# A change to a kernel

A Trainium2 kernel in raw Bass for eight cores. Each change is traced through the code before it is run; then its result is given, and at the end why.

## The inputs

The reference program's inputs, by name, type and shape, before any split over the cores:

~~~text
x: float32 [16, 128, 1024]
ctx_4096: float32 [16, 128, 1024]
L0_xattn_Wq: float32 [1024, 1024]
L0_xattn_bq: float32 [1024]
L0_xattn_Wk: float32 [1024, 256]
L0_xattn_bk: float32 [256]
L0_xattn_Wv: float32 [1024, 256]
L0_xattn_bv: float32 [256]
L0_xattn_Wo: float32 [1024, 1024]
L0_xattn_bo: float32 [1024]
L0_ffn_kernel: bool [1024, 1024]
L0_ffn_scale: float32 []
~~~

## The kernel

This version passes the check below. Parts that the changes do not touch are left out, as marked.

~~~python
import concourse.bass as bass
from concourse import mybir
F32 = mybir.dt.float32
F32R = mybir.dt.float32r
F16 = mybir.dt.float16
ALU = mybir.AluOpType
ACT = mybir.ActivationFunctionType
AX = mybir.AxisListType.X
N_CORES = 8
N_BATCH = 16
NB = N_BATCH // N_CORES
P = 128
D = 1024
KC = D // P
TOK = NB * P
HD = 32
NKV = 8
G = 4
U4 = P // HD
J = NKV // U4
KV = NKV * HD
HI, LO = 0, 1
TERMS = ((HI, HI), (HI, LO), (LO, HI))
EPS = 1e-5
SOFTMAX_SCALE = float(HD) ** -0.5
P_EXC = 0.8
N_EXC = round(D * P_EXC)
INHIBIT = -4.0
FFN_UP = 256.0
HALF = D // 2
KVX = TOK + 2 * KV
AHEAD = 3
RAW = 6
PR = 4
N_COLS = J * G + J + KV + 1
KB = 1024
WQ_PAIRS = KC // 2
KVX_CUT = TOK + KV
C_BK, C_BV, C_SCALE = J * G, J * G + J, J * G + J + KV
WQ0_AFTER = (6, 7, 7, 7)
def raw_order():
    order = []
    for k in range(KC):
        order += [("kvx", k, 0, KVX_CUT), ("kvx", k, KVX_CUT, KVX)] if k == 0 else [("kvx", k, 0, KVX)]
        order += [("wq", 0, pair) for pair in range(WQ_PAIRS) if WQ0_AFTER[pair] == k]
    order += [("wq", 1, pair) for pair in range(WQ_PAIRS)] + [("wo", k) for k in range(KC)]
    return order
RAW_CHUNKS = raw_order()
C_WQ1 = RAW_CHUNKS.index(("wq", 1, 0))
C_WO = RAW_CHUNKS.index(("wo", 0))
GROUPS = tuple((b, j) for j in range(J) for b in range(NB))
UNITS = tuple((b, j, g) for b, j in GROUPS for g in range(G))
N_UNIT = len(UNITS)
FFN_COLS = (((0, HALF), (HALF, D)), ((0, HALF), (HALF, D - P), (D - P, D)))
FFN_FIRST = (0, len(FFN_COLS[0]))
N_WARM = 24
SP_STEPS = (
    ("load_x", 0), ("load_raw", 0), ("load_raw", 1), ("load_raw", 2), ("load_raw", 3), ("load_raw", 4),
    ("load_raw", 5), ("load_x", 1), ("load_raw", 6), ("load_raw", 7), ("load_raw", 9), ("load_cols",),
    ("load_raw", 8), ("load_raw", 10), ("load_raw", 11), ("load_raw", 12), ("load_raw", 13), ("load_raw", 14),
    ("load_raw", 15), ("load_raw", 16), ("load_raw", 17), ("load_raw", 18), ("load_bo",), ("load_raw", 19),
    ("load_raw", 20), ("load_raw", 21), ("load_raw", 22), ("load_raw", 23), ("load_raw", 24), ("load_x2", 0),
    ("load_x2", 1), ("store", 0, 0), ("store", 0, 1), ("store", 1, 0), ("store", 1, 1), ("store", 1, 2),)
POOL_STEPS = (
    ("inv_std", 0), ("split_lo", 4, 0, 1), ("split_lo", 5, 0, 1), ("inv_std", 1), ("split_lo", 9, 0, 1),
    ("split_lo", 8, 0, 2), ("scale_consts",), ("split_lo", 12, 1, 2), ("split_lo", 13, 0, 2),
    ("split_lo", 14, 0, 1), ("split_lo", 15, 1, 2), ("split_lo", 16, 0, 1), ("normalise", 0),
    ("split_lo", 18, 0, 2), ("normalise", 1), ("split_lo", 18, 1, 2), ("normalise", 2), ("normalise", 3),
    ("normalise", 4), ("normalise", 5), ("split_lo", 17, 1, 2), ("normalise", 6), ("split_lo", 19, 1, 2),
    ("load_ffn",), ("normalise", 7), ("normalise", 8), ("split_lo", 20, 0, 2), ("normalise", 9),
    ("normalise", 10), ("split_lo", 20, 1, 2), ("split_lo", 21, 0, 2), ("normalise", 11), ("normalise", 12),
    ("normalise", 13), ("split_lo", 23, 1, 2), ("normalise", 14), ("normalise", 15), ("split_lo", 24, 0, 2),
    ("add_bo", 0), ("split_lo", 24, 1, 2), ("add_bo", 1), ("inv_std", 2), ("inv_std", 3),)
ACT_STEPS = (
    ("split_hi", 0), ("split_hi", 1), ("split_hi", 2), ("split_hi", 3), ("split_hi", 4), ("split_hi", 5),
    ("split_hi", 6), ("split_hi", 7), ("xt_out", 0), ("split_hi", 9), ("split_hi", 8), ("xt_out", 1),
    ("split_hi", 10), ("k_out", 0), ("split_hi", 12), ("split_hi", 11), ("k_out", 1), ("split_hi", 13),
    ("split_hi", 14), ("split_hi", 15), ("q_out", 0, 0), ("q_out", 0, 1), ("split_hi", 16), ("q_out", 0, 2),
    ("split_hi", 17), ("q_out", 0, 3), ("split_hi", 18), ("exps", 0), ("exps", 1), ("q_out", 1, 0), ("exps", 2),
    ("q_out", 1, 1), ("split_hi", 20), ("exps", 3), ("exps", 4), ("exps", 5), ("exps", 6), ("split_hi", 19),
    ("q_out", 1, 2), ("exps", 7), ("y_out", 0), ("exps", 8), ("q_out", 1, 3), ("split_hi", 21), ("pt_out", 5),
    ("exps", 9), ("exps", 10), ("exps", 11), ("exps", 12), ("y_out", 1), ("split_hi", 24), ("exps", 13),
    ("exps", 14), ("split_hi", 22), ("split_hi", 23), ("y_out", 2), ("exps", 15), ("pt_out", 14),
    ("pt_out", 15), ("y_out", 3), ("x2t_out", 0), ("x2t_out", 1),)
DVE_STEPS = (
    ("x_stats", 0), ("split_lo", 0, 0, 1), ("split_lo", 1, 0, 1), ("split_lo", 2, 0, 1), ("x_norm", 0),
    ("split_lo", 3, 0, 1), ("x_stats", 1), ("split_lo", 6, 0, 1), ("split_lo", 7, 0, 1), ("x_norm", 1),
    ("xt_out", 0), ("xt_out", 1), ("split_lo", 8, 1, 2), ("split_lo", 10, 1, 2), ("split_lo", 10, 0, 2),
    ("k_copy", 0), ("split_lo", 11, 0, 2), ("split_lo", 12, 0, 2), ("split_lo", 11, 1, 2),
    ("split_lo", 13, 1, 2), ("k_out", 0), ("q_out", 0, 0), ("k_out", 1), ("q_out", 0, 1),
    ("split_lo", 15, 0, 2), ("v_out", 0), ("q_out", 0, 2), ("row_max", 0), ("v_out", 1), ("q_out", 0, 3),
    ("row_max", 1), ("row_max", 2), ("recip", 0), ("q_out", 1, 0), ("k_copy", 1), ("recip", 1), ("row_max", 3),
    ("q_out", 1, 1), ("pt_out", 0), ("recip", 2), ("row_max", 4), ("row_max", 5), ("recip", 3), ("row_max", 6),
    ("pt_out", 1), ("recip", 4), ("pt_out", 2), ("recip", 5), ("split_lo", 17, 0, 2), ("pt_out", 3),
    ("recip", 6), ("row_max", 7), ("pt_out", 4), ("row_max", 8), ("recip", 7), ("q_out", 1, 2), ("y_out", 0),
    ("split_lo", 19, 0, 2), ("q_out", 1, 3), ("recip", 8), ("row_max", 9), ("row_max", 10), ("pt_out", 6),
    ("row_max", 11), ("recip", 9), ("pt_out", 7), ("recip", 10), ("row_max", 12), ("row_max", 13),
    ("recip", 11), ("pt_out", 8), ("recip", 12), ("row_max", 14), ("pt_out", 9), ("y_out", 1), ("pt_out", 10),
    ("recip", 13), ("split_lo", 21, 1, 2), ("pt_out", 11), ("row_max", 15), ("recip", 14),
    ("split_lo", 22, 1, 2), ("split_lo", 22, 0, 2), ("pt_out", 12), ("y_out", 2), ("recip", 15),
    ("split_lo", 23, 0, 2), ("pt_out", 13), ("x2_out", 0, 0), ("y_out", 3), ("x2_out", 0, 1), ("x2_stats", 0),
    ("x2_norm", 0), ("x2t_out", 0), ("x2_out", 1, 0), ("x2_out", 1, 1), ("x2_stats", 1), ("ffn_out", 0, 0),
    ("x2_norm", 1), ("x2t_out", 1), ("ffn_out", 0, 1), ("ffn_out", 1, 0), ("ffn_out", 1, 1), ("ffn_out", 1, 2),)
PE_STEPS = (
    ("kv_chunk", 0), ("kv_chunk", 1), ("transpose_x", 0), ("kv_chunk", 2), ("kv_chunk", 3), ("kv_chunk", 4),
    ("kv_chunk", 5), ("kv_chunk", 6), ("transpose_x", 1), ("kv_chunk", 7), ("q_steps", 0, 0, 0, 1),
    ("q_steps", 0, 2, 0, 1), ("q_steps", 0, 1, 0, 1), ("q_steps", 0, 0, 1, 2), ("q_steps", 0, 2, 1, 2),
    ("q_steps", 0, 3, 0, 1), ("q_steps", 0, 2, 2, 3), ("q_steps", 0, 0, 2, 3), ("q_steps", 0, 3, 1, 2),
    ("q_steps", 0, 2, 3, 4), ("q_steps", 0, 1, 1, 2), ("q_steps", 0, 3, 2, 3), ("q_steps", 0, 1, 2, 3),
# ... lines 110 to 132 left out
def nth(table, *step):
    at = table.index(step)
    return sum(other[0] == step[0] for other in table[:at + 1])
PT_BY_ACT = tuple(step[1] for step in ACT_STEPS if step[0] == "pt_out")
def wait(engine, semaphore, count):
    if count > 0:
        engine.wait_ge(semaphore, count)
def attention_ffn(nc, kvx, x, wq, cols, wo, bo, ffn_w, out):
    base = (nc.sbuf_base + 31) // 32 * 32
    R_KVX = base
    R_WQ0 = R_KVX + KC * 2 * KVX * 4
    R_WQ1 = R_WQ0 + 32 * KB
    R_XT = R_WQ1 + 32 * KB
    R_QY = R_XT + 16 * KB
    R_KPK = R_QY + 16 * KB
    R_X = R_KPK + 16 * KB
    R_PT = R_X + 8 * KB
    R_RAW = R_PT + 8 * KB
    R_END = R_RAW + RAW * 4 * KB
    def at(name, shape, dtype, offset):
        return nc.alloc_sbuf_tensor_at(name, shape, dtype, offset=offset)
    cursor = [R_END]
    def const(name, shape, dtype):
        size = 4
        for s in shape[1:]:
            size *= s
        t = at(name, shape, dtype, cursor[0])
        cursor[0] += (size + 31) // 32 * 32
        return t
# ... lines 162 to 164 left out
    qy = at("qy", [P, J, G, 2, TOK], F32R, R_QY)
    kpk = [at(f"kpk{j}", [P, NB, 2, 2, 2, P], F32R, R_KPK + j * 8 * KB) for j in range(J)]
# ... lines 167 to 171 left out
    WO_A = 5
# ... lines 173 to 180 left out
    ident = const("ident", [P, P], F32)
    cols_s = const("cols_s", [P, N_COLS], F32)
# ... lines 183 to 187 left out
    ve = const("ve", [P, 1], F32)
    rstd = [const(f"rstd{i}", [P, 1], F32) for i in range(2)]
    bq_d = const("bq_d", [P, J * G], F32)
    rstd_q = [const(f"rstd_q{i}", [P, 1], F32) for i in range(2)]
    rstd_inh = [const(f"rstd_inh{i}", [P, 1], F32) for i in range(2)]
    nb = [const(f"nb{i}", [P, U4], F32) for i in range(AHEAD)]
    sums = [const(f"sums{i}", [P, U4], F32) for i in range(2)]
    rsum = [const(f"rsum{i}", [P, U4], F32) for i in range(2)]
    assert cursor[0] <= nc.sbuf_usable_end, (cursor[0], nc.sbuf_usable_end)
    bank = [nc.alloc_psum_tensor(f"bank{i}", [P, HALF], F32) for i in range(8)]
    k_bank, v_bank, x_t = bank[0:2], bank[2:4], bank[6:8]
    q_bank = [bank[4:8], [bank[4], bank[5], bank[4], bank[5]]]
    score, prob_t, y_bank = bank[0:3], [bank[3], bank[6]], bank[7]
# ... lines 201 to 203 left out
    def sem(name):
        return nc.alloc_semaphore(name)
    kvx_loaded = [sem(f"kvx_loaded{i}") for i in range(KC + 1)]
    raw_loaded = [sem(f"raw_loaded{i}") for i in range(RAW)]
    x_loaded = [sem(f"x_loaded{b}") for b in range(NB)]
    x2_loaded = [sem(f"x2_loaded{b}") for b in range(NB)]
    out_stored = [sem(f"out_stored{b}") for b in range(NB)]
    const_loaded, bo_loaded, ffn_loaded = sem("const_loaded"), sem("bo_loaded"), sem("ffn_loaded")
    const_made, k_zeroed = sem("const_made"), sem("k_zeroed")
    raw_hi, raw_lo_dve, raw_lo_pool = sem("raw_hi"), sem("raw_lo_dve"), sem("raw_lo_pool")
    kv_done, k_hi, k_ready, v_ready = sem("kv_done"), sem("k_hi"), sem("k_ready"), sem("v_ready")
    k_low = sem("k_low")
    ln_stat, ln_var, ln_ve, ln_rstd, ln_scale = (
        sem("ln_stat"), sem("ln_var"), sem("ln_ve"), sem("ln_rstd"), sem("ln_scale"))
    xn_ready, xt_done, xt_hi, xt_ready = sem("xn_ready"), sem("xt_done"), sem("xt_hi"), sem("xt_ready")
    q_done, q_hi, q_ready = sem("q_done"), sem("q_hi"), sem("q_ready")
    qk_done, neg_max_ready = sem("qk_done"), sem("neg_max_ready")
    exp_done, rsum_ready, prob_ready = sem("exp_done"), sem("rsum_ready"), sem("prob_ready")
    tp_done, pv_done = sem("tp_done"), sem("pv_done")
    pt_ready_dve, pt_ready_act = sem("pt_ready_dve"), sem("pt_ready_act")
    y_hi, y_ready = sem("y_hi"), sem("y_ready")
    xbo_ready, o_done, x2_ready = sem("xbo_ready"), sem("o_done"), sem("x2_ready")
    xn2_ready, x2t_done, x2t_hi, x2t_ready = (
        sem("xn2_ready"), sem("x2t_done"), sem("x2t_hi"), sem("x2t_ready"))
    ffn_done, out_ready = sem("ffn_done"), sem("out_ready")
    N_CONST_MADE = 6
    def raw_part(i, part):
        chunk = RAW_CHUNKS[i]
        if chunk[0] == "kvx":
            _, k, c0, c1 = chunk
            return kvx_s[:, k, part, c0:c1], kvx_raw[k][:, c0:c1]
        slot = raw[slot_use(i) % RAW]
        if chunk[0] == "wq":
            _, j, pair = chunk
            return wq_s[j][:, pair, part, :, :].rearrange("p k c -> p (k c)"), slot[:, :]
        return wo_part(chunk[1], part), slot[:, :]
    def slot_use(i):
        return sum(c[0] != "kvx" for c in RAW_CHUNKS[:i])
    def kvx_count(i):
        return sum(c[0] == "kvx" for c in RAW_CHUNKS[:i])
    def slot_chunk(u):
        return [i for i, c in enumerate(RAW_CHUNKS) if c[0] != "kvx"][u]
    def wo_part(k, part):
        return wo_a[:, k, part, :] if k < WO_A else wo_b[:, k - WO_A, part, :]
    def lo_count(table, i, part):
        pieces = [step for step in table if step[0] == "split_lo"]
        return max((n + 1 for n, (_, chunk, h, halves) in enumerate(pieces)
                    if chunk == i and (part is None or halves == 1 or h == part)), default=0)
    def wait_split(engine, *chunks, part=None):
        wait(engine, raw_lo_pool, max(lo_count(POOL_STEPS, i, part) for i in chunks))
        wait(engine, raw_lo_dve, max(lo_count(DVE_STEPS, i, part) for i in chunks))
    def wait_pt(engine, units):
        by_act = sum(n < units for n in PT_BY_ACT)
        wait(engine, pt_ready_dve, units - by_act)
        wait(engine, pt_ready_act, by_act)
    def half(tile):
        return slice(tile * 2 * HD, (tile + 1) * 2 * HD), slice((1 - tile) * 2 * HD, (2 - tile) * 2 * HD)
    def k_block(u, j, part):
        return kpk[j][u * HD:(u + 1) * HD, :, u // 2, part, u % 2, :]
    def q_count(j, g):
        return j * G + g + 1
    block = nc.Block()
    with block:
        @block.sync
        def _(sp):
            def load_x(b):
                sp.dma_start(x_raw[b][:, :], x[b * P:(b + 1) * P, :]).then_inc(x_loaded[b], 16)
            def load_cols():
                sp.dma_start(cols_s[:, :], cols).then_inc(const_loaded, 16)
            def load_raw(i):
                if RAW_CHUNKS[i][0] == "kvx":
                    _, k, c0, c1 = RAW_CHUNKS[i]
                    sp.dma_start(kvx_raw[k][:, c0:c1], kvx[k, :, c0:c1]).then_inc(kvx_loaded[kvx_count(i)], 16)
                else:
                    u = slot_use(i)
                    if u >= RAW:
                        wait_split(sp, slot_chunk(u - RAW))
                    src = wq[RAW_CHUNKS[i][1], RAW_CHUNKS[i][2]] if i < C_WO else wo[RAW_CHUNKS[i][1]]
                    sp.dma_start(raw[u % RAW][:, :], src).then_inc(raw_loaded[u % RAW], 16)
            def load_bo():
                sp.wait_ge(q_done, G)
                sp.dma_start(bo_s[:, :], bo.partition_broadcast(P)).then_inc(bo_loaded, 16)
            def load_x2(b):
                sp.wait_ge(q_done, J * G)
                sp.dma_start(x2[b][:, :], x[b * P:(b + 1) * P, :]).then_inc(x2_loaded[b], 16)
            def store(b, i):
                c0, c1 = FFN_COLS[b][i]
                sp.wait_ge(out_ready, FFN_FIRST[b] + i + 1)
                sp.dma_start(out[b * P:(b + 1) * P, c0:c1], x2[b][:, c0:c1]).then_inc(out_stored[b], 16)
            for step, *i in SP_STEPS:
                if step == "load_x":
                    load_x(*i)
                elif step == "load_cols":
                    load_cols()
                elif step == "load_raw":
                    load_raw(*i)
                elif step == "load_bo":
                    load_bo()
                elif step == "load_x2":
                    load_x2(*i)
                elif step == "store":
                    store(*i)
            for b in range(NB):
                sp.wait_ge(out_stored[b], len(FFN_COLS[b]) * 16)
        @block.gpsimd
        def _(pool):
            pool.memset(ident[:, :], 0.0).then_inc(const_made, 1)
            pool.memset(minus_half[:, :], -0.5).then_inc(const_made, 1)
            pool.memset(eps_s[:, :], EPS).then_inc(const_made, 1)
            pool.wait_ge(const_made, 3)
            pool.affine_select(out=ident[:, :], in_=ident[:, :], compare_op=ALU.not_equal, fill=1.0,
                               base=0, pattern=[[-1, P]], channel_multiplier=1).then_inc(const_made, 1)
            for j in range(J):
                pool.memset(kpk[j][:, :, :, :, :, :].rearrange("p b t h s k -> p (b t h s k)").bitcast(F32),
                            0.0).then_inc(k_zeroed, 1)
            def inv_std(i):
                b = i % NB
                pool.wait_ge(ln_var, i + 1)
                pool.tensor_tensor(ve[:, :], mv[b][:, 1:2], eps_s[:, :], ALU.add).then_inc(ln_ve, 1)
                pool.wait_ge(ln_ve, i + 1)
                pool.tensor_tensor(rstd[b][:, :], ve[:, :], minus_half[:, :], ALU.pow).then_inc(ln_rstd, 1)
                pool.wait_ge(ln_rstd, i + 1)
                pool.tensor_scalar((rstd_q if i < NB else rstd_inh)[b][:, :], rstd[b][:, :],
                                   SOFTMAX_SCALE if i < NB else INHIBIT, None, ALU.mult).then_inc(ln_scale, 1)
            def split_lo(i, h, halves):
                lo, whole = raw_part(i, LO)
                hi, _ = raw_part(i, HI)
                width = whole.shape[1] // halves
                cols = slice(h * width, (h + 1) * width)
                pool.wait_ge(raw_hi, nth(ACT_STEPS, "split_hi", i))
                pool.tensor_tensor(lo[:, cols], whole[:, cols], hi[:, cols].bitcast(F32),
                                   ALU.subtract).then_inc(raw_lo_pool, 1)
            def scale_consts():
                pool.wait_ge(const_loaded, 16)
                pool.tensor_scalar(scale_d[:, :], cols_s[:, C_SCALE:C_SCALE + 1], 1.0 / FFN_UP, None,
                                   ALU.mult).then_inc(const_made, 1)
                pool.tensor_scalar(bq_d[:, :], cols_s[:, 0:J * G], SOFTMAX_SCALE, None,
                                   ALU.mult).then_inc(const_made, 1)
            def normalise(n):
                pool.wait_ge(rsum_ready, n + 1)
                pool.tensor_tensor(pr[n % PR][:, :, :], pr[n % PR][:, :, :],
                                   rsum[n % 2][:, :].unsqueeze(2).broadcast_to([P, U4, P]),
                                   ALU.mult).then_inc(prob_ready, 1)
            def add_bo(b):
                pool.wait_ge(bo_loaded, 16)
                pool.wait_ge(x2_loaded[b], 16)
                pool.tensor_tensor(x2[b][:, :], x2[b][:, :], bo_s[:, :], ALU.add).then_inc(xbo_ready, 1)
            def load_ffn():
                pool.wait_ge(q_done, J * G)
                pool.dma_start(ffn_s[:, :, :], ffn_w.rearrange("(k p) n -> p k n", p=P)).then_inc(ffn_loaded, 16)
            for step, *i in POOL_STEPS:
                if step == "split_lo":
                    split_lo(*i)
                elif step == "inv_std":
                    inv_std(*i)
                elif step == "scale_consts":
                    scale_consts()
                elif step == "normalise":
                    normalise(*i)
                elif step == "load_ffn":
                    load_ffn()
                elif step == "add_bo":
                    add_bo(*i)
        @block.scalar
        def _(act):
            def split_hi(i):
                if RAW_CHUNKS[i][0] == "kvx":
                    act.wait_ge(kvx_loaded[kvx_count(i)], 16)
                else:
                    u = slot_use(i)
                    act.wait_ge(raw_loaded[u % RAW], 16 * (u // RAW + 1))
                if i == C_WQ1:
                    wait_split(act, *[c for c in range(C_WQ1) if RAW_CHUNKS[c][0] == "kvx"])
                if i == C_WO:
                    act.wait_ge(kv_done, J + NB)
                if i == C_WO + WO_A:
                    act.wait_ge(q_done, G)
                hi, whole = raw_part(i, HI)
                act.activation(hi, whole, ACT.Copy).then_inc(raw_hi, 1)
            def xt_out(b):
                for r in range(2):
                    act.wait_ge(xt_done, 2 * b + r + 1)
                    act.activation(xt[:, 4 * r:4 * r + 4, HI, b * P:(b + 1) * P],
                                   x_t[r][:, :].rearrange("p (k t) -> p k t", k=4), ACT.Copy).then_inc(xt_hi, 1)
            def k_out(j):
                act.wait_ge(kv_done, j + 1)
                act.wait_ge(k_zeroed, j + 1)
                act.wait_ge(const_loaded, 16)
                for u in range(U4):
                    rows = slice(u * HD, (u + 1) * HD)
                    act.activation(k_block(u, j, HI), k_bank[j][rows, 0:TOK].rearrange("p (b k) -> p b k", b=NB),
                                   ACT.Identity, bias=cols_s[rows, C_BK + j:C_BK + j + 1]).then_inc(k_hi, 1)
            def q_out(j, g):
                act.wait_ge(q_done, q_count(j, g))
                act.wait_ge(const_made, N_CONST_MADE)
                m = j * G + g
                act.activation(qy[:, j, g, :, :], q_bank[j][g][:, 0:TOK].unsqueeze(1).broadcast_to([P, 2, TOK]),
                               ACT.Identity, bias=bq_d[:, m:m + 1]).then_inc(q_hi, 1)
            def exps(n):
                act.wait_ge(neg_max_ready, n + 1)
                wait(act, tp_done, n - PR + 1)
                wait(act, rsum_ready, n - 1)
                for u in range(U4):
                    last = act.activation(pr[n % PR][:, u, :], score[n % AHEAD][:, u * P:(u + 1) * P], ACT.Exp,
                                          bias=nb[n % AHEAD][:, u:u + 1],
                                          accum_out=sums[n % 2][:, u:u + 1])
                last.then_inc(exp_done, 1)
            def y_out(grp):
                b, j = GROUPS[grp]
                act.wait_ge(pv_done, grp + 1)
                act.activation(qy[:, j, :, HI, b * P:(b + 1) * P],
                               y_bank[:, :].rearrange("p (g q) -> p g q", g=G), ACT.Copy).then_inc(y_hi, 1)
            def pt_out(n):
                act.wait_ge(tp_done, n + 1)
                wait(act, pv_done, n // G - 1)
                act.activation(pt[n // G % 2][:, :, n % G, :], prob_t[n % 2][:, :].rearrange("p (u q) -> p u q", u=U4),
                               ACT.Copy).then_inc(pt_ready_act, 1)
            def x2t_out(b):
                for r in range(2):
                    act.wait_ge(x2t_done, 2 * b + r + 1)
                    act.activation(xnt[b][:, HI, 4 * r:4 * r + 4, :],
                                   x2t_bank[b][r][:, :].rearrange("p (k t) -> p k t", k=4), ACT.Copy,
                                   scale=FFN_UP).then_inc(x2t_hi, 1)
# ... lines 427 to 444 left out
        def _(dve):
            def split_lo(i, h, halves):
                lo, whole = raw_part(i, LO)
                hi, _ = raw_part(i, HI)
                width = whole.shape[1] // halves
                cols = slice(h * width, (h + 1) * width)
                dve.wait_ge(raw_hi, nth(ACT_STEPS, "split_hi", i))
                dve.tensor_tensor(lo[:, cols], whole[:, cols], hi[:, cols].bitcast(F32),
                                  ALU.subtract).then_inc(raw_lo_dve, 1)
            def ln_stats(i, src, h):
                if h == 0:
                    wait(dve, ln_var, i)
                dve.bn_stats(st[:, h, :], src[:, h * HALF:(h + 1) * HALF]).then_inc(ln_stat, 1)
            def ln_aggregate(i):
                dve.wait_ge(ln_stat, 2 * i + 2)
                dve.bn_aggr(mv[i % NB][:, :], st[:, :, :].rearrange("p a b -> p (a b)")).then_inc(ln_var, 1)
            def x_stats(b):
                dve.wait_ge(x_loaded[b], 16)
                for h in range(2):
                    ln_stats(b, x_raw[b], h)
                ln_aggregate(b)
            def x_norm(b):
                dve.wait_ge(ln_scale, b + 1)
                dve.tensor_scalar(x_raw[b][:, :], x_raw[b][:, :], mv[b][:, 0:1], rstd_q[b][:, 0:1],
                                  ALU.subtract, ALU.mult).then_inc(xn_ready, 1)
            def xt_out(b):
                for r in range(2):
                    dve.wait_ge(xt_hi, 2 * b + r + 1)
                    dst = xt[:, 4 * r:4 * r + 4, :, b * P:(b + 1) * P]
                    dve.tensor_tensor(dst[:, :, LO, :], x_t[r][:, :].rearrange("p (k t) -> p k t", k=4),
                                      dst[:, :, HI, :].bitcast(F32), ALU.subtract).then_inc(xt_ready, 1)
            def k_out(j):
                dve.wait_ge(const_loaded, 16)
                for u in range(U4):
                    rows = slice(u * HD, (u + 1) * HD)
                    dve.wait_ge(k_hi, U4 * j + u + 1)
                    dve.scalar_tensor_tensor(
                        out=k_block(u, j, LO), in0=k_bank[j][rows, 0:TOK].rearrange("p (b k) -> p b k", b=NB),
                        scalar=cols_s[rows, C_BK + j:C_BK + j + 1], in1=k_block(u, j, HI).bitcast(F32),
                        op0=ALU.add, op1=ALU.subtract).then_inc(k_low, 1)
            def k_copy(j):
                dve.wait_ge(k_hi, U4 * (j + 1))
                for tile in range(2):
                    own, other = half(tile)
                    last = dve.tensor_copy(
                        kpk[j][other, :, tile, HI, :, :].rearrange("p b s k -> p b (s k)"),
                        kpk[j][own, :, tile, HI, :, :].rearrange("p b s k -> p b (s k)"))
                last.then_inc(k_ready, 1)
            def v_out(b):
                dve.wait_ge(const_loaded, 16)
                dve.wait_ge(kv_done, J + b + 1)
                dve.tensor_tensor(v_s[:, b, :], v_bank[b][:, 0:KV], cols_s[:, C_BV:C_BV + KV],
                                  ALU.add).then_inc(v_ready, 1)
            def q_out(j, g):
                dve.wait_ge(q_hi, q_count(j, g))
                m = j * G + g
                for tile in range(2):
                    own, other = half(tile)
                    last = dve.scalar_tensor_tensor(
                        out=qy[other, j, g, tile, :], in0=q_bank[j][g][own, 0:TOK], scalar=bq_d[own, m:m + 1],
                        in1=qy[own, j, g, tile, :].bitcast(F32), op0=ALU.add, op1=ALU.subtract)
                last.then_inc(q_ready, 1)
            def row_max(n):
                dve.wait_ge(qk_done, n + 1)
                dve.tensor_reduce(nb[n % AHEAD][:, :], score[n % AHEAD][:, :].rearrange("p (u k) -> p u k", u=U4),
                                  AX, ALU.max, negate=True).then_inc(neg_max_ready, 1)
            def recip(n):
                dve.wait_ge(exp_done, n + 1)
                wait(dve, prob_ready, n - 1)
                dve.reciprocal(rsum[n % 2][:, :], sums[n % 2][:, :]).then_inc(rsum_ready, 1)
            def pt_out(n):
                dve.wait_ge(tp_done, n + 1)
                wait(dve, pv_done, n // G - 1)
                dve.tensor_copy(pt[n // G % 2][:, :, n % G, :],
                                prob_t[n % 2][:, :].rearrange("p (u q) -> p u q", u=U4)).then_inc(pt_ready_dve, 1)
            def y_out(grp):
                b, j = GROUPS[grp]
                dve.wait_ge(y_hi, grp + 1)
                dst = qy[:, j, :, :, b * P:(b + 1) * P]
                dve.tensor_tensor(dst[:, :, LO, :], y_bank[:, :].rearrange("p (g q) -> p g q", g=G),
                                  dst[:, :, HI, :].bitcast(F32), ALU.subtract).then_inc(y_ready, 1)
            def x2_out(b, h):
                dve.wait_ge(o_done, 2 * b + h + 1)
                dve.wait_ge(xbo_ready, b + 1)
                cols = slice(h * HALF, (h + 1) * HALF)
                dve.tensor_tensor(x2[b][:, cols], o_bank[b][h][:, :], x2[b][:, cols],
                                  ALU.add).then_inc(x2_ready, 1)
                dve.wait_ge(x2_ready, 2 * b + h + 1)
                ln_stats(NB + b, x2[b], h)
            def x2_stats(b):
                ln_aggregate(NB + b)
            def x2_norm(b):
                dve.wait_ge(ln_scale, NB + b + 1)
                dve.tensor_scalar(xn2[b][:, 0:N_EXC], x2[b][:, 0:N_EXC], mv[b][:, 0:1], rstd[b][:, 0:1],
                                  ALU.subtract, ALU.mult)
                dve.tensor_scalar(xn2[b][:, N_EXC:D], x2[b][:, N_EXC:D], mv[b][:, 0:1], rstd_inh[b][:, 0:1],
                                  ALU.subtract, ALU.mult).then_inc(xn2_ready, 1)
            def x2t_out(b):
                for r in range(2):
                    dve.wait_ge(x2t_hi, 2 * b + r + 1)
                    dve.scalar_tensor_tensor(
                        out=xnt[b][:, LO, 4 * r:4 * r + 4, :],
                        in0=x2t_bank[b][r][:, :].rearrange("p (k t) -> p k t", k=4), scalar=FFN_UP,
                        in1=xnt[b][:, HI, 4 * r:4 * r + 4, :],
                        op0=ALU.mult, op1=ALU.subtract).then_inc(x2t_ready, 1)
            def ffn_out(b, i):
                dve.wait_ge(ffn_done, FFN_FIRST[b] + i + 1)
                c0, c1 = FFN_COLS[b][i]
                cols = slice(c0, c1)
                dve.scalar_tensor_tensor(out=x2[b][:, cols], in0=ffn_bank[b][i][:, 0:c1 - c0], scalar=scale_d[:, 0:1],
                                         in1=x2[b][:, cols], op0=ALU.mult, op1=ALU.add).then_inc(out_ready, 1)
            for step, *i in DVE_STEPS:
                if step == "split_lo":
# ... lines 558 to 564 left out
                elif step == "k_out":
                    k_out(*i)
                elif step == "v_out":
                    v_out(*i)
                elif step == "q_out":
                    q_out(*i)
                elif step == "k_copy":
                    k_copy(*i)
                elif step == "row_max":
                    row_max(*i)
                elif step == "recip":
                    recip(*i)
                elif step == "pt_out":
                    pt_out(*i)
# ... lines 579 to 586 left out
                elif step == "x2t_out":
                    x2t_out(*i)
                elif step == "ffn_out":
                    ffn_out(*i)
        @block.tensor
        def _(pe):
            def kv_chunk(k):
                wait_split(pe, RAW_CHUNKS.index(("kvx", k, 0, KVX if k else KVX_CUT)))
                for j in range(J):
                    for w_part, c_part in TERMS:
                        last = pe.matmul(k_bank[j][:, 0:TOK],
                                         kvx_s[:, k, w_part, TOK + j * P:TOK + (j + 1) * P],
                                         kvx_s[:, k, c_part, 0:TOK],
                                         start=k == 0 and (w_part, c_part) == TERMS[0],
                                         stop=k == KC - 1 and (w_part, c_part) == TERMS[-1])
                    if k == KC - 1:
                        last.then_inc(kv_done, 1)
                if k == 0:
                    wait_split(pe, RAW_CHUNKS.index(("kvx", k, KVX_CUT, KVX)))
                for b in range(NB):
                    for c_part, w_part in TERMS:
                        last = pe.matmul(v_bank[b][:, 0:KV], kvx_s[:, k, c_part, b * P:(b + 1) * P],
                                         kvx_s[:, k, w_part, TOK + KV:TOK + 2 * KV],
                                         start=k == 0 and (c_part, w_part) == TERMS[0],
                                         stop=k == KC - 1 and (c_part, w_part) == TERMS[-1])
                    if k == KC - 1:
                        last.then_inc(kv_done, 1)
            def transpose_x(b):
                pe.wait_ge(xn_ready, b + 1)
                for r in range(2):
                    wait(pe, xt_ready, 2 * (b - 1) + r + 1)
                    for k in range(4):
                        c = 4 * r + k
                        last = pe.transpose(x_t[r][:, k * P:(k + 1) * P], x_raw[b][:, c * P:(c + 1) * P],
                                            ident[:, :])
                    last.then_inc(xt_done, 1)
            def q_steps(j, g, k0, k1):
                for k in range(k0, k1):
                    if k == 0 and j == 0:
                        pe.wait_ge(xt_ready, 2 * NB)
                    if k == 0 and j == 1:
                        pe.wait_ge(q_ready, q_count(0, g) if g < 2 else q_count(1, g - 2))
                    wait_split(pe, RAW_CHUNKS.index(("wq", j, k // 2)), part=k % 2)
                    for w_part, x_part in TERMS:
                        last = pe.matmul(q_bank[j][g][:, 0:TOK],
                                         wq_s[j][:, k // 2, w_part, k % 2, g * P:(g + 1) * P], xt[:, k, x_part, :],
                                         start=k == 0 and (w_part, x_part) == TERMS[0],
                                         stop=k == KC - 1 and (w_part, x_part) == TERMS[-1])
                    if k == KC - 1:
                        last.then_inc(q_done, 1)
            def scores(n):
                b, j, g = UNITS[n]
                pe.wait_ge(q_ready, q_count(j, g))
                if (b, g) == (0, 0):
                    pe.wait_ge(k_low, U4 * (j + 1))
                    pe.wait_ge(k_ready, j + 1)
                if n == 1:
                    pe.wait_ge(k_low, U4 * J)
                if n == 2:
                    pe.wait_ge(v_ready, 1)
                wait(pe, exp_done, n - AHEAD + 1)
                for tile in range(2):
                    for k_p in (HI, LO):
                        last = pe.matmul(score[n % AHEAD][:, tile * 2 * P:(tile + 1) * 2 * P],
                                         qy[:, j, g, tile, b * P:(b + 1) * P],
                                         kpk[j][:, b, tile, k_p, :, :].rearrange("p s k -> p (s k)"),
                                         start=k_p == HI, stop=k_p == LO)
                last.then_inc(qk_done, 1)
            def transpose_p(n):
                pe.wait_ge(prob_ready, n + 1)
                if n == 0:
                    pe.wait_ge(v_ready, NB)
                if n == 1:
                    pe.wait_ge(q_ready, q_count(0, 2))
                wait_pt(pe, n - 1)
                for u in range(U4):
                    last = pe.transpose(prob_t[n % 2][:, u * P:(u + 1) * P], pr[n % PR][:, u, :], ident[:, :])
                last.then_inc(tp_done, 1)
            def attend(grp):
                b, j = GROUPS[grp]
                wait_pt(pe, G * (grp + 1))
                if grp == 0:
                    pe.wait_ge(q_ready, q_count(0, 3))
                wait(pe, y_ready, grp)
                for u in range(U4):
                    head = j * U4 + u
                    last = pe.matmul(y_bank[u * HD:(u + 1) * HD, :], v_s[:, b, head * HD:(head + 1) * HD],
                                     pt[grp % 2][:, u, :, :].rearrange("p g q -> p (g q)"), start=True, stop=True)
                last.then_inc(pv_done, 1)
# ... lines 676 to 693 left out
            def transpose_x2(b):
                pe.wait_ge(xn2_ready, b + 1)
                if b == 0:
                    wait_pt(pe, N_UNIT)
                    pe.wait_ge(exp_done, N_UNIT)
                for r in range(2):
                    for k in range(4):
                        c = 4 * r + k
                        last = pe.transpose(x2t_bank[b][r][:, k * P:(k + 1) * P],
                                            xn2[b][:, c * P:(c + 1) * P], ident[:, :])
                    last.then_inc(x2t_done, 1)
            def ffn(b, s0, s1):
                for s in range(s0, s1):
# ... lines 707 to 716 left out
                    for part in (HI, LO):
                        last = pe.matmul(ffn_bank[b][i][:, 0:c1 - c0], xnt[b][:, part, k, :], ffn_s[:, k, c0:c1],
                                         start=k == 0 and part == HI, stop=k == KC - 1 and part == LO)
                    if k == KC - 1:
                        last.then_inc(ffn_done, 1)
            pe.wait_ge(const_made, 4)
            for _ in range(N_WARM):
                pe.transpose(x_t[1][:, 0:P], ident[:, :], ident[:, :])
            for step, *i in PE_STEPS:
                if step == "kv_chunk":
                    kv_chunk(*i)
                elif step == "transpose_x":
                    transpose_x(*i)
                elif step == "q_steps":
# ... lines 731 to 743 left out
def kernel(x, ctx_4096, L0_xattn_Wq, L0_xattn_bq, L0_xattn_Wk, L0_xattn_bk, L0_xattn_Wv, L0_xattn_bv,
# ... lines 745 to 771 left out
    args = [nc.dram_tensor(n, a.shape, mybir.dt.from_np(a.dtype), kind="ExternalInput").ap()
            for n, a in in_maps[0].items()]
    out = nc.dram_tensor("out", (TOK, D), F32, kind="ExternalOutput").ap()
# ... lines 775 to 778 left out
~~~

## The check

Each version is built for the chip and then run in the instruction-level simulator with its race detector on. The run must end, and the outputs must be finite and agree with the reference within bounds. A version can fail by a data race, a semaphore race, a deadlock, NaN or inf, wrong values, a read of memory that it has not written, or a refusal by the build. The simulator fills memory that was never written with NaN and refuses most reads of bytes that still belong to an earlier tile.

## Change 1, to the kernel above

~~~diff
--- before.py
+++ after.py
@@ -53,13 +53,15 @@
 N_UNIT = len(UNITS)
 FFN_COLS = (((0, HALF), (HALF, D)), ((0, HALF), (HALF, D - P), (D - P, D)))
 FFN_FIRST = (0, len(FFN_COLS[0]))
-N_WARM = 24
+N_WARM = 16
+N_FILL = 28
 SP_STEPS = (
-    ("load_x", 0), ("load_raw", 0), ("load_raw", 1), ("load_raw", 2), ("load_raw", 3), ("load_raw", 4),
-    ("load_raw", 5), ("load_x", 1), ("load_raw", 6), ("load_raw", 7), ("load_raw", 9), ("load_cols",),
+    ("load_raw", 0), ("load_raw", 1), ("load_raw", 2), ("load_x", 0), ("load_raw", 3), ("load_raw", 4),
+    ("load_x", 1), ("load_raw", 5), ("load_raw", 6), ("load_raw", 7), ("load_raw", 9), ("load_cols",),
     ("load_raw", 8), ("load_raw", 10), ("load_raw", 11), ("load_raw", 12), ("load_raw", 13), ("load_raw", 14),
-    ("load_raw", 15), ("load_raw", 16), ("load_raw", 17), ("load_raw", 18), ("load_bo",), ("load_raw", 19),
-    ("load_raw", 20), ("load_raw", 21), ("load_raw", 22), ("load_raw", 23), ("load_raw", 24), ("load_x2", 0),
+    ("spread_k", 0), ("spread_k", 1), ("load_raw", 15), ("load_raw", 16), ("load_raw", 17), ("load_raw", 18),
+    ("load_bo",), ("load_raw", 19), ("load_raw", 20), ("load_raw", 21), ("load_raw", 22), ("load_raw", 23),
+    ("load_raw", 24), ("move_q", 0), ("move_q", 1), ("move_q", 2), ("move_q", 3), ("load_x2", 0),
     ("load_x2", 1), ("store", 0, 0), ("store", 0, 1), ("store", 1, 0), ("store", 1, 1), ("store", 1, 2),)
 POOL_STEPS = (
     ("inv_std", 0), ("split_lo", 4, 0, 1), ("split_lo", 5, 0, 1), ("inv_std", 1), ("split_lo", 9, 0, 1),
@@ -86,21 +88,21 @@
     ("x_stats", 0), ("split_lo", 0, 0, 1), ("split_lo", 1, 0, 1), ("split_lo", 2, 0, 1), ("x_norm", 0),
     ("split_lo", 3, 0, 1), ("x_stats", 1), ("split_lo", 6, 0, 1), ("split_lo", 7, 0, 1), ("x_norm", 1),
     ("xt_out", 0), ("xt_out", 1), ("split_lo", 8, 1, 2), ("split_lo", 10, 1, 2), ("split_lo", 10, 0, 2),
-    ("k_copy", 0), ("split_lo", 11, 0, 2), ("split_lo", 12, 0, 2), ("split_lo", 11, 1, 2),
-    ("split_lo", 13, 1, 2), ("k_out", 0), ("q_out", 0, 0), ("k_out", 1), ("q_out", 0, 1),
-    ("split_lo", 15, 0, 2), ("v_out", 0), ("q_out", 0, 2), ("row_max", 0), ("v_out", 1), ("q_out", 0, 3),
-    ("row_max", 1), ("row_max", 2), ("recip", 0), ("q_out", 1, 0), ("k_copy", 1), ("recip", 1), ("row_max", 3),
-    ("q_out", 1, 1), ("pt_out", 0), ("recip", 2), ("row_max", 4), ("row_max", 5), ("recip", 3), ("row_max", 6),
-    ("pt_out", 1), ("recip", 4), ("pt_out", 2), ("recip", 5), ("split_lo", 17, 0, 2), ("pt_out", 3),
-    ("recip", 6), ("row_max", 7), ("pt_out", 4), ("row_max", 8), ("recip", 7), ("q_out", 1, 2), ("y_out", 0),
-    ("split_lo", 19, 0, 2), ("q_out", 1, 3), ("recip", 8), ("row_max", 9), ("row_max", 10), ("pt_out", 6),
-    ("row_max", 11), ("recip", 9), ("pt_out", 7), ("recip", 10), ("row_max", 12), ("row_max", 13),
-    ("recip", 11), ("pt_out", 8), ("recip", 12), ("row_max", 14), ("pt_out", 9), ("y_out", 1), ("pt_out", 10),
-    ("recip", 13), ("split_lo", 21, 1, 2), ("pt_out", 11), ("row_max", 15), ("recip", 14),
-    ("split_lo", 22, 1, 2), ("split_lo", 22, 0, 2), ("pt_out", 12), ("y_out", 2), ("recip", 15),
-    ("split_lo", 23, 0, 2), ("pt_out", 13), ("x2_out", 0, 0), ("y_out", 3), ("x2_out", 0, 1), ("x2_stats", 0),
-    ("x2_norm", 0), ("x2t_out", 0), ("x2_out", 1, 0), ("x2_out", 1, 1), ("x2_stats", 1), ("ffn_out", 0, 0),
-    ("x2_norm", 1), ("x2t_out", 1), ("ffn_out", 0, 1), ("ffn_out", 1, 0), ("ffn_out", 1, 1), ("ffn_out", 1, 2),)
+    ("split_lo", 11, 0, 2), ("split_lo", 12, 0, 2), ("split_lo", 11, 1, 2), ("split_lo", 13, 1, 2),
+    ("k_out", 0), ("q_out", 0, 0), ("k_out", 1), ("q_out", 0, 1), ("split_lo", 15, 0, 2), ("v_out", 0),
+    ("q_out", 0, 2), ("row_max", 0), ("v_out", 1), ("q_out", 0, 3), ("row_max", 1), ("row_max", 2),
+    ("recip", 0), ("q_out", 1, 0), ("recip", 1), ("row_max", 3), ("q_out", 1, 1), ("pt_out", 0), ("recip", 2),
+    ("row_max", 4), ("row_max", 5), ("recip", 3), ("row_max", 6), ("pt_out", 1), ("recip", 4), ("pt_out", 2),
+    ("recip", 5), ("split_lo", 17, 0, 2), ("pt_out", 3), ("recip", 6), ("row_max", 7), ("pt_out", 4),
+    ("row_max", 8), ("recip", 7), ("q_out", 1, 2), ("y_out", 0), ("split_lo", 19, 0, 2), ("q_out", 1, 3),
+    ("recip", 8), ("row_max", 9), ("row_max", 10), ("pt_out", 6), ("row_max", 11), ("recip", 9), ("pt_out", 7),
+    ("recip", 10), ("row_max", 12), ("row_max", 13), ("recip", 11), ("pt_out", 8), ("recip", 12),
+    ("row_max", 14), ("pt_out", 9), ("y_out", 1), ("pt_out", 10), ("recip", 13), ("split_lo", 21, 1, 2),
+    ("pt_out", 11), ("row_max", 15), ("recip", 14), ("split_lo", 22, 1, 2), ("split_lo", 22, 0, 2),
+    ("pt_out", 12), ("y_out", 2), ("recip", 15), ("split_lo", 23, 0, 2), ("pt_out", 13), ("x2_out", 0, 0),
+    ("y_out", 3), ("x2_out", 0, 1), ("x2_stats", 0), ("x2_norm", 0), ("x2t_out", 0), ("x2_out", 1, 0),
+    ("x2_out", 1, 1), ("x2_stats", 1), ("ffn_out", 0, 0), ("x2_norm", 1), ("x2t_out", 1), ("ffn_out", 0, 1),
+    ("ffn_out", 1, 0), ("ffn_out", 1, 1), ("ffn_out", 1, 2),)
 PE_STEPS = (
     ("kv_chunk", 0), ("kv_chunk", 1), ("transpose_x", 0), ("kv_chunk", 2), ("kv_chunk", 3), ("kv_chunk", 4),
     ("kv_chunk", 5), ("kv_chunk", 6), ("transpose_x", 1), ("kv_chunk", 7), ("q_steps", 0, 0, 0, 1),
@@ -191,6 +193,8 @@
     rstd_q = [const(f"rstd_q{i}", [P, 1], F32) for i in range(2)]
     rstd_inh = [const(f"rstd_inh{i}", [P, 1], F32) for i in range(2)]
     nb = [const(f"nb{i}", [P, U4], F32) for i in range(AHEAD)]
+    q_low = [const(f"q_low{i}", [P, TOK], F32R) for i in range(2)]
+    k_split = [at(f"k_split{j}", [P, 2, TOK], F32R, r) for j, r in enumerate((R_PT, cursor[0] - 2 * KB))]
     sums = [const(f"sums{i}", [P, U4], F32) for i in range(2)]
     rsum = [const(f"rsum{i}", [P, U4], F32) for i in range(2)]
     assert cursor[0] <= nc.sbuf_usable_end, (cursor[0], nc.sbuf_usable_end)
@@ -211,8 +215,10 @@
     const_loaded, bo_loaded, ffn_loaded = sem("const_loaded"), sem("bo_loaded"), sem("ffn_loaded")
     const_made, k_zeroed = sem("const_made"), sem("k_zeroed")
     raw_hi, raw_lo_dve, raw_lo_pool = sem("raw_hi"), sem("raw_lo_dve"), sem("raw_lo_pool")
-    kv_done, k_hi, k_ready, v_ready = sem("kv_done"), sem("k_hi"), sem("k_ready"), sem("v_ready")
+    kv_done, k_hi, v_ready = sem("kv_done"), sem("k_hi"), sem("v_ready")
     k_low = sem("k_low")
+    k_spread = [sem(f"k_spread{j}") for j in range(J)]
+    q_moved = [sem(f"q_moved{g}") for g in range(G)]
     ln_stat, ln_var, ln_ve, ln_rstd, ln_scale = (
         sem("ln_stat"), sem("ln_var"), sem("ln_ve"), sem("ln_rstd"), sem("ln_scale"))
     xn_ready, xt_done, xt_hi, xt_ready = sem("xn_ready"), sem("xt_done"), sem("xt_hi"), sem("xt_ready")
@@ -227,6 +233,7 @@
         sem("xn2_ready"), sem("x2t_done"), sem("x2t_hi"), sem("x2t_ready"))
     ffn_done, out_ready = sem("ffn_done"), sem("out_ready")
     N_CONST_MADE = 6
+    N_SPREAD = 3 * U4
     def raw_part(i, part):
         chunk = RAW_CHUNKS[i]
         if chunk[0] == "kvx":
@@ -258,8 +265,6 @@
         wait(engine, pt_ready_act, by_act)
     def half(tile):
         return slice(tile * 2 * HD, (tile + 1) * 2 * HD), slice((1 - tile) * 2 * HD, (2 - tile) * 2 * HD)
-    def k_block(u, j, part):
-        return kpk[j][u * HD:(u + 1) * HD, :, u // 2, part, u % 2, :]
     def q_count(j, g):
         return j * G + g + 1
     block = nc.Block()
@@ -280,6 +285,22 @@
                         wait_split(sp, slot_chunk(u - RAW))
                     src = wq[RAW_CHUNKS[i][1], RAW_CHUNKS[i][2]] if i < C_WO else wo[RAW_CHUNKS[i][1]]
                     sp.dma_start(raw[u % RAW][:, :], src).then_inc(raw_loaded[u % RAW], 16)
+            def spread_k(j):
+                sp.wait_ge(k_zeroed, j + 1)
+                sp.wait_ge(k_hi, j + 1)
+                sp.wait_ge(k_low, j + 1)
+                for u in range(U4):
+                    own = slice(u * HD, (u + 1) * HD)
+                    low = slice((u + 2) % U4 * HD, ((u + 2) % U4 + 1) * HD)
+                    for rows, part in ((own, HI), (low, HI), (own, LO)):
+                        sp.dma_start(kpk[j][rows, :, u // 2, part, u % 2, :],
+                                     k_split[j][own, part, :].rearrange("p (b k) -> p b k", b=NB)
+                                     ).then_inc(k_spread[j], 16)
+            def move_q(g):
+                sp.wait_ge(q_ready, q_count(1, g))
+                for tile in range(2):
+                    own, other = half(tile)
+                    sp.dma_start(qy[other, 1, g, tile, :], q_low[g % 2][own, :]).then_inc(q_moved[g], 16)
             def load_bo():
                 sp.wait_ge(q_done, G)
                 sp.dma_start(bo_s[:, :], bo.partition_broadcast(P)).then_inc(bo_loaded, 16)
@@ -297,6 +318,10 @@
                     load_cols()
                 elif step == "load_raw":
                     load_raw(*i)
+                elif step == "spread_k":
+                    spread_k(*i)
+                elif step == "move_q":
+                    move_q(*i)
                 elif step == "load_bo":
                     load_bo()
                 elif step == "load_x2":
@@ -387,12 +412,9 @@
                                    x_t[r][:, :].rearrange("p (k t) -> p k t", k=4), ACT.Copy).then_inc(xt_hi, 1)
             def k_out(j):
                 act.wait_ge(kv_done, j + 1)
-                act.wait_ge(k_zeroed, j + 1)
                 act.wait_ge(const_loaded, 16)
-                for u in range(U4):
-                    rows = slice(u * HD, (u + 1) * HD)
-                    act.activation(k_block(u, j, HI), k_bank[j][rows, 0:TOK].rearrange("p (b k) -> p b k", b=NB),
-                                   ACT.Identity, bias=cols_s[rows, C_BK + j:C_BK + j + 1]).then_inc(k_hi, 1)
+                act.activation(k_split[j][:, HI, :], k_bank[j][:, 0:TOK], ACT.Identity,
+                               bias=cols_s[:, C_BK + j:C_BK + j + 1]).then_inc(k_hi, 1)
             def q_out(j, g):
                 act.wait_ge(q_done, q_count(j, g))
                 act.wait_ge(const_made, N_CONST_MADE)
@@ -475,21 +497,10 @@
                                       dst[:, :, HI, :].bitcast(F32), ALU.subtract).then_inc(xt_ready, 1)
             def k_out(j):
                 dve.wait_ge(const_loaded, 16)
-                for u in range(U4):
-                    rows = slice(u * HD, (u + 1) * HD)
-                    dve.wait_ge(k_hi, U4 * j + u + 1)
-                    dve.scalar_tensor_tensor(
-                        out=k_block(u, j, LO), in0=k_bank[j][rows, 0:TOK].rearrange("p (b k) -> p b k", b=NB),
-                        scalar=cols_s[rows, C_BK + j:C_BK + j + 1], in1=k_block(u, j, HI).bitcast(F32),
-                        op0=ALU.add, op1=ALU.subtract).then_inc(k_low, 1)
-            def k_copy(j):
-                dve.wait_ge(k_hi, U4 * (j + 1))
-                for tile in range(2):
-                    own, other = half(tile)
-                    last = dve.tensor_copy(
-                        kpk[j][other, :, tile, HI, :, :].rearrange("p b s k -> p b (s k)"),
-                        kpk[j][own, :, tile, HI, :, :].rearrange("p b s k -> p b (s k)"))
-                last.then_inc(k_ready, 1)
+                dve.wait_ge(k_hi, j + 1)
+                dve.scalar_tensor_tensor(
+                    out=k_split[j][:, LO, :], in0=k_bank[j][:, 0:TOK], scalar=cols_s[:, C_BK + j:C_BK + j + 1],
+                    in1=k_split[j][:, HI, :].bitcast(F32), op0=ALU.add, op1=ALU.subtract).then_inc(k_low, 1)
             def v_out(b):
                 dve.wait_ge(const_loaded, 16)
                 dve.wait_ge(kv_done, J + b + 1)
@@ -498,6 +509,15 @@
             def q_out(j, g):
                 dve.wait_ge(q_hi, q_count(j, g))
                 m = j * G + g
+                if j == 1:
+                    if g < 2:
+                        dve.wait_ge(k_spread[1], 16 * N_SPREAD)
+                    else:
+                        dve.wait_ge(q_moved[g - 2], 2 * 16)
+                    dve.scalar_tensor_tensor(
+                        out=q_low[g % 2][:, :], in0=q_bank[j][g][:, 0:TOK], scalar=bq_d[:, m:m + 1],
+                        in1=qy[:, j, g, 0, :].bitcast(F32), op0=ALU.add, op1=ALU.subtract).then_inc(q_ready, 1)
+                    return
                 for tile in range(2):
                     own, other = half(tile)
                     last = dve.scalar_tensor_tensor(
@@ -568,8 +588,6 @@
                     v_out(*i)
                 elif step == "q_out":
                     q_out(*i)
-                elif step == "k_copy":
-                    k_copy(*i)
                 elif step == "row_max":
                     row_max(*i)
                 elif step == "recip":
@@ -590,6 +608,9 @@
                     ffn_out(*i)
         @block.tensor
         def _(pe):
+            def warm(n):
+                for _ in range(n):
+                    pe.transpose(x_t[1][:, 0:P], ident[:, :], ident[:, :])
             def kv_chunk(k):
                 wait_split(pe, RAW_CHUNKS.index(("kvx", k, 0, KVX if k else KVX_CUT)))
                 for j in range(J):
@@ -611,6 +632,8 @@
                                          stop=k == KC - 1 and (c_part, w_part) == TERMS[-1])
                     if k == KC - 1:
                         last.then_inc(kv_done, 1)
+                if k == 0:
+                    warm(N_FILL)
             def transpose_x(b):
                 pe.wait_ge(xn_ready, b + 1)
                 for r in range(2):
@@ -636,12 +659,14 @@
                         last.then_inc(q_done, 1)
             def scores(n):
                 b, j, g = UNITS[n]
-                pe.wait_ge(q_ready, q_count(j, g))
+                if j == 0:
+                    pe.wait_ge(q_ready, q_count(j, g))
+                elif b == 0:
+                    pe.wait_ge(q_moved[g], 2 * 16)
                 if (b, g) == (0, 0):
-                    pe.wait_ge(k_low, U4 * (j + 1))
-                    pe.wait_ge(k_ready, j + 1)
+                    pe.wait_ge(k_spread[j], 16 * N_SPREAD)
                 if n == 1:
-                    pe.wait_ge(k_low, U4 * J)
+                    pe.wait_ge(k_low, J)
                 if n == 2:
                     pe.wait_ge(v_ready, 1)
                 wait(pe, exp_done, n - AHEAD + 1)
@@ -720,8 +745,7 @@
                     if k == KC - 1:
                         last.then_inc(ffn_done, 1)
             pe.wait_ge(const_made, 4)
-            for _ in range(N_WARM):
-                pe.transpose(x_t[1][:, 0:P], ident[:, :], ident[:, :])
+            warm(N_WARM)
             for step, *i in PE_STEPS:
                 if step == "kv_chunk":
                     kv_chunk(*i)
~~~

### Trace

1. The diff, in order.
 - `N_WARM` goes from 24 to 16 and `N_FILL = 28` is new: PE transposes into `x_t[1]` (bank 7).
 - `SP_STEPS`: `load_x` moves, `spread_k` 0 and 1 go between `load_raw` 14 and 15, and `move_q` 0 to 3 come after `load_raw` 24.
 - `DVE_STEPS`: both `k_copy` steps go and the rest keep their order.
 - New SBUF: `q_low` (two of [P, 256] F32R) and `k_split` (two of [P, 2, 256] F32R, one at `R_PT` and one at `cursor[0] - 2 * KB`).
 - Semaphores: `k_ready` goes; `k_spread[j]`, `q_moved[g]` and `N_SPREAD = 12` come.
 - SP gets the `spread_k` and `move_q` bodies.
 - ACT and DVE `k_out` use one full-height instruction each.
 - DVE `q_out` for j=1 writes `q_low`.
 - PE: `warm`, the fill in `kv_chunk(0)`, and the waits of `scores`.
 - `ACT_STEPS` and `PE_STEPS` are not altered.

2. Warm transposes. `pe.wait_ge(const_made, 4)` precedes them, so `ident` is complete. The fill writes bank 7 after chunk 0. Chunks accumulate in banks 0 to 3, so a start flag in bank 7 clears nothing of theirs. `transpose_x(0)` follows on the same PE queue, and the Trainium skill says matmuls start and complete in program order.

3. Space and aliasing. TOK = 256, so each `q_low` is 1024 B and the pair is 2 KiB. `k_split[1]` is 2*256*4 = 2048 B and starts 2 KiB below the cursor just after `q_low`, so it covers exactly that pair. `k_split[0]` covers 2 KiB at `R_PT`. The named regions take 48+32+32+16+16+16+8+8+24 = 200 KiB, with constants after them. Some constants are in omitted lines, so their total cannot be formed; growth is 2 KiB.

4. Does `q_low` overwrite `k_split[1]` too early? DVE `q_out(1,0)` and `q_out(1,1)` first do `dve.wait_ge(k_spread[1], 16 * N_SPREAD)`. That is 192, the full sum of 4*3 DMAs at 16 each, so every read has landed. `q_out(1,2)` waits `q_moved[0]` at 32, both reads of slot 0; `q_out(1,3)` waits `q_moved[1]`. The overlap is ordered.

5. Does `pt` overwrite `k_split[0]` early? `pt_out(0)` needs `tp_done` 1, after the probabilities of unit 0, after `scores(0)`, which waits `k_spread[0]` at 192. That chain covers the reads.

6. Are the K values right? For u=0, rows 0:32 get HI and LO and rows 64:96 get HI. For u=3, the low rows are (3+2)%4 = 1, rows 32:64. The removed `k_copy` moved rows 0:64 to 64:128 for tile 0 and back for tile 1, so the placement agrees. SP waits `k_zeroed` before writing, replacing the ACT wait that was removed. `k_low` is now one per j, and `scores(1)` waits `J` = 2, which still covers bank 1.

7. Are the Q values right? For tile 0, `q_low[0:64]` goes to `qy[64:128]`, where the old instruction put it. DVE reads `qy[:, 1, g, 0, :]` before `q_ready`, and the DMA starts after `q_count(1, g)`. `scores` waits 32 for b=0; UNITS puts (b=1, j=1) later on the same queue. The new DVE operands are one PSUM tensor and one SBUF tensor, both from partition 0.

8. Can SP pass its new waits? Chunk indices: 0 to 7 are kvx pieces through k=6, 8 is wq0 pair 0, 9 is kvx k=7, 10 to 12 are wq0 pairs 1 to 3, 13 to 16 are wq1, 17 to 24 are wo. SP issues `("load_raw", 14), ("spread_k", 0), ("spread_k", 1), ("load_raw", 15)`. `spread_k(0)` needs `k_hi` 1 and `k_low` 1. ACT `k_out(0)` comes after `split_hi` 10. DVE `k_out(0)` comes after pieces of chunks 11, 12 and 13; those chunks are loaded before SP blocks, and ACT reaches them without chunk 15. `spread_k(0)` proceeds.

9. `spread_k(1)`: `sp.wait_ge(k_hi, j + 1)` needs 2. ACT's order is `("k_out", 1), ("split_hi", 13), ("split_hi", 14), ("split_hi", 15), ("q_out", 0, 0)`, so `k_hi` 2 arrives. `sp.wait_ge(k_low, j + 1)` needs 2, and only DVE `k_out(1)` gives the second increment.

10. What stands before DVE `k_out(1)`? The new order reads `("k_out", 0), ("q_out", 0, 0), ("k_out", 1)`. DVE `q_out(0,0)` begins with `dve.wait_ge(q_hi, q_count(j, g))`, so `q_hi` must be 1. The only increment of `q_hi` is ACT `q_out`, and ACT `q_out(0,0)` stands behind `split_hi(15)`.

11. What does `split_hi(15)` need? `slot_use(15)` counts chunks 8, 10, 11, 12, 13 and 14, so u = 6, slot 0. ACT waits `raw_loaded[0]` at `16 * (6 // 6 + 1)` = 32. Chunk 8 (u = 0) gave 16. The next 16 come only from `load_raw(15)`, which SP issues after `spread_k(1)`.

12. The ring is closed. SP in `spread_k(1)` waits for `k_low` 2; DVE in `q_out(0,0)` waits for `q_hi` 1; ACT in `split_hi(15)` waits for `raw_loaded[0]` 32; SP has not issued that load. Could another path break it? The raw loads are issued by SP alone, `k_low` is incremented by DVE alone and `q_hi` by ACT alone, each queue taking its steps in table order. In the old table `load_raw(15)` followed 14 directly and waited only for chunk 8's split, so no such ring existed. The ring does not depend on timing.

13. Remaining places. `move_q(g)` waits for `q_ready` up to 8 after all raw loads are issued. `load_x2` behind it already waited `q_done` 8. Moving `load_x` alters no buffer or count. Bodies of `ffn`, `kernel` and `project` are partly omitted and do not bear on the ring.

14. Weighing: the data movement, the aliased buffers and the DMA counts close. The ring of steps 9 to 12 is certain on every schedule and is met before any output. No illegal operand was found that would stop the build sooner. The forecast is a hang with SP, DVE and ACT waiting on one another.

Verdict before the run: it deadlocks (chance of passing: 3 in 100).

### Result

The version was refused by the build.

~~~text
ValueError: only gpsimd can initiate dmas that cast (dtypes that differ, or float32r to float32r), but attempted to cast in_=AP(tensor=SBTensorHandle(name='k_split0_110', shape=VecI64([128, 2, 256]), dtype=dt.float32r, base_partition=0, manual_sbuf_range=(188544, 190592), manual_base_name='k_split0', donated_from=None), offset=0, ap=[[512, 32], [128, 2], [1, 128]], const_val=None, runtime_checks=(), dep_tracking_offset=None) to out=AP(tensor=SBTensorHandle(name='kpk0_54', shape=VecI64([128, 2, 2, 2, 2, 128]), dtype=dt.float32r, base_partition=0, manual_sbuf_range=(163968, 172160), manual_base_name='kpk0', donated_from=None), offset=0, ap=[[2048, 32], [1024, 2], [1, 128]], const_val=None, runtime_checks=(), dep_tracking_offset=None)
  line 799, in kernel: attention_ffn(nc, *args, out)
  line 272, in attention_ffn: @block.sync
  line 322, in _: spread_k(*i)
  line 296, in spread_k: sp.dma_start(kpk[j][rows, :, u // 2, part, u % 2, :],
~~~

## Trying a fix

The message refuses the first DMA of `spread_k`: source `k_split0` and destination `kpk0` are both float32r, and SP may not issue a DMA that counts as a cast. The change brought it in by making these copies DMAs; `move_q` does the same from `q_low` to `qy`. Both producers already wrote float32r outputs, so a repair needs only a byte copy: viewing both ends as F32 keeps the SP queue, bytes and counts, unlike a move to gpsimd. The refusal hides the ring of steps 9 to 12, which stays certain: SP waits for `k_low` 2, DVE for `q_hi` 1, ACT for load 15. DVE `k_out(1)` needs only `k_hi` 2, which ACT gives before `split_hi(13)`. Placing it before DVE `q_out(0,0)` opens the ring and leaves the new SP order intact.

~~~diff
--- before.py
+++ after.py
@@ -90,5 +90,5 @@
     ("xt_out", 0), ("xt_out", 1), ("split_lo", 8, 1, 2), ("split_lo", 10, 1, 2), ("split_lo", 10, 0, 2),
     ("split_lo", 11, 0, 2), ("split_lo", 12, 0, 2), ("split_lo", 11, 1, 2), ("split_lo", 13, 1, 2),
-    ("k_out", 0), ("q_out", 0, 0), ("k_out", 1), ("q_out", 0, 1), ("split_lo", 15, 0, 2), ("v_out", 0),
+    ("k_out", 0), ("k_out", 1), ("q_out", 0, 0), ("q_out", 0, 1), ("split_lo", 15, 0, 2), ("v_out", 0),
     ("q_out", 0, 2), ("row_max", 0), ("v_out", 1), ("q_out", 0, 3), ("row_max", 1), ("row_max", 2),
     ("recip", 0), ("q_out", 1, 0), ("recip", 1), ("row_max", 3), ("q_out", 1, 1), ("pt_out", 0), ("recip", 2),
@@ -294,6 +294,6 @@
                     low = slice((u + 2) % U4 * HD, ((u + 2) % U4 + 1) * HD)
                     for rows, part in ((own, HI), (low, HI), (own, LO)):
-                        sp.dma_start(kpk[j][rows, :, u // 2, part, u % 2, :],
-                                     k_split[j][own, part, :].rearrange("p (b k) -> p b k", b=NB)
+                        sp.dma_start(kpk[j][rows, :, u // 2, part, u % 2, :].bitcast(F32),
+                                     k_split[j][own, part, :].rearrange("p (b k) -> p b k", b=NB).bitcast(F32)
                                      ).then_inc(k_spread[j], 16)
             def move_q(g):
@@ -301,5 +301,6 @@
                 for tile in range(2):
                     own, other = half(tile)
-                    sp.dma_start(qy[other, 1, g, tile, :], q_low[g % 2][own, :]).then_inc(q_moved[g], 16)
+                    sp.dma_start(qy[other, 1, g, tile, :].bitcast(F32),
+                                 q_low[g % 2][own, :].bitcast(F32)).then_inc(q_moved[g], 16)
             def load_bo():
                 sp.wait_ge(q_done, G)
~~~

F32 on both ends is no cast, and 12 DMAs still give 192 and two still give 32. `k_low` 2 no longer depends on load 15. DVE `q_out(1,2)` waits for `move_q(0)`, behind load 24; the splits that loads 23 and 24 need depend on nothing later than `recip(5)`, so no second ring appears. Space is unchanged. The main risk is a build rule that float32r matmul operands be written as float32r, though the F32 memset of `kpk` already passes. Chance of passing: 80 in 100.

The patched version passed the check.

The run confirms that the build takes the F32 views and that the two edits together end without a hang or a race; it was not made on a chip. No run had the views without the reordering, so the ring rests on the printed tables alone. The patch cures the refusal and keeps both DMA paths. The reordering gives DVE `q_out(0,0)` no new condition to wait for: ACT raises `k_hi` to 2 before it raises `q_hi` to 1.

## Why change 1 failed

The Trainium skill's page on DMA bandwidth and descriptors decides the case: a float32r source is read as float32, so a float32r destination always makes the DMA a cast, and casts are for GpSimd alone. Before the change no DMA made these moves: ACT and DVE instructions wrote the blocks of `kpk` and the low rows of `qy`, and the rule is about DMAs.

On a chip. The build refuses this version, so no program exists and nothing reaches a chip.

The trace in hindsight. Step 14 went wrong: "No illegal operand was found that would stop the build sooner." Step 7 had looked only at the new DVE operands. Steps 6 and 7 checked the rows that the new DMAs move and took for granted that SP could move the dtype. The printed `F32R` of `kpk`, `qy`, `q_low` and `k_split`, set beside `sp.dma_start`, would have shown the refusal.

Steps 9 to 12 recount correctly: chunks 8, 10, 11, 12, 13 and 14 give u = 6 for chunk 15, so `raw_loaded[0]` must reach 32, and SP, DVE and ACT wait in a circle. That is a second fault by the printed tables, though no run showed it, since the build refuses first. The patched version does not have it, because `k_low` reaches 2 without chunk 15. The verdict failed because the trace missed the refusal, which comes ahead of any hang.

To carry over. When a change adds a DMA, check the dtype of both sides against the issuing engine: dtypes that differ, and also float32r to float32r, count as a cast, which only GpSimd may issue. Where the source is an SBUF tensor, as here, that already holds float32r values and only the bytes have to move, viewing both sides as float32 makes it a plain copy that SP may issue.
